# A change to a kernel

A Trainium2 kernel in raw Bass. Each change is traced through the code before it is run; then its result is given, and at the end why.

## The inputs

From the reference program:

~~~python
kernel_name = 'mk_gps_d2_gnn_r16_07cff4'
~~~

The reference program's inputs, by name, type and shape:

~~~text
x: float32 [3125, 256]
src: int32 [50000]
dst: int32 [50000]
L0_gnn_weight: float32 [256, 256]
L0_gnn_attn_l: float32 [4, 64]
L0_gnn_attn_r: float32 [4, 64]
L0_mix_w_qkv: float32 [768, 256, 5]
L0_mix_bn_gamma: float32 [768]
L0_mix_bn_beta: float32 [768]
L0_mix_w_dw: float32 [768, 1, 5]
L0_mix_w_pw: float32 [768, 32, 1]
L0_mix_w_res: float32 [256, 512, 1]
L0_mix_b_res: float32 [256]
L0_ffn_W_gat: float32 [256, 16]
L0_ffn_att_src: float32 [4, 4]
L0_ffn_att_dst: float32 [4, 4]
L0_ffn_b_gat: float32 [16]
L0_ffn_ln_gamma: float32 [16]
L0_ffn_ln_beta: float32 [16]
L0_ffn_W1: float32 [4, 256, 512]
L0_ffn_b1: float32 [4, 512]
L0_ffn_W2: float32 [4, 512, 256]
L0_ffn_b2: float32 [4, 256]
L0_ffn_edge_index: int32 [2, 65536]
L1_gnn_W_w: float32 [256, 256]
L1_gnn_W_b: float32 [256]
L1_gnn_a: float32 [256]
L1_mix_Wq: float32 [256, 256]
L1_mix_bq: float32 [256]
L1_mix_Wk: float32 [256, 256]
L1_mix_bk: float32 [256]
L1_mix_Wv: float32 [256, 256]
L1_mix_bv: float32 [256]
L1_mix_Wo: float32 [256, 256]
L1_mix_bo: float32 [256]
L1_mix_W1: float32 [256, 1024]
L1_mix_b1: float32 [1024]
L1_mix_W2: float32 [1024, 256]
L1_mix_b2: float32 [256]
L1_mix_ln1_g: float32 [256]
L1_mix_ln1_b: float32 [256]
L1_mix_ln2_g: float32 [256]
L1_mix_ln2_b: float32 [256]
L1_ffn_Wr: float32 [256, 8]
L1_ffn_W1s: float32 [256, 1024]
L1_ffn_b1s: float32 [1024]
L1_ffn_W2s: float32 [1024, 256]
L1_ffn_b2s: float32 [256]
L1_ffn_W1p: float32 [8, 256, 1024]
L1_ffn_b1p: float32 [8, 1024]
L1_ffn_W2p: float32 [8, 1024, 256]
L1_ffn_b2p: float32 [8, 256]
~~~

## The kernel

This version passes the check below. Parts that the changes do not touch are left out, as marked.

~~~python
import math
import numpy as np
import concourse.bass as bass
from concourse import mybir
from contextlib import ExitStack
FP32 = mybir.dt.float32
FP16 = mybir.dt.float16
BF16 = mybir.dt.bfloat16
I32 = mybir.dt.int32
ALU = mybir.AluOpType
ACT = mybir.ActivationFunctionType
AX = mybir.AxisListType
N = 3125
P = 125
NT = N // P
D = 256
# ... lines 17 to 19 left out
BIG = 1e30
# ... lines 21 to 35 left out
    def sem(self, name):
        self.sems.append(self.nc.alloc_semaphore(name))
        return self.sems[-1]
    def sb(self, name, shape, dt=FP32):
        return self.scope.enter_context(self.nc.sbuf_tensor(name, shape, dt))
    def dram(self, name, shape, dt=FP32):
        return self.nc.dram_tensor(name, shape, dt).ap()
class Stage:
    def __init__(self, m):
        self.m = m
    def __enter__(self):
        self.outer, self.m.scope = self.m.scope, ExitStack()
        self.sems, self.m.sems = self.m.sems, []
        return self
    def __exit__(self, *a):
        self.m.scope.close()
        self.m.scope = self.outer
        self.m.nc.clear_and_free_semaphores(self.m.sems)
        self.m.nc.all_engine_barrier()
        self.m.sems = self.sems
# ... lines 56 to 60 left out
        lo = self.used
# ... lines 62 to 69 left out
        self.sem, self.all = m.sem(name), 0
# ... lines 71 to 78 left out
    for rows in (slice(0, WHOLE), slice(WHOLE, P)):
# ... lines 80 to 102 left out
    m.XA = m.sb("X", [128, NT * D])
    m.X = m.XA[:P, :]
    m.ident = m.sb("ident", [128, 128])
    m.ps = [m.keep.enter_context(nc.psum_tensor(f"bank{i}", [128, 512], FP32)) for i in range(8)]
# ... lines 107 to 109 left out
        def _(pool):
            pool.memset(m.ident[:, :], 0.0)
            pool.drain()
            pool.affine_select(out=m.ident[:, :], in_=m.ident[:, :], compare_op=ALU.not_equal, fill=1.0,
                               base=0, pattern=[[-1, 128]], channel_multiplier=1)
            pool.drain()
LAG = 3
def turn_tiles(m, block, tag, ready, first=None, product=None):
    turned, moved = m.sem(tag + "_turned"), m.sem(tag + "_moved")
    xt = m.XT[:, :].rearrange("p (k n) -> p k n", k=K2)
    @block.tensor
    def _(pe):
        def body(t, j):
            pe.wait_ge(ready, t + 1)
            pe.wait_ge(moved, t + 1)
            for k in range(K2):
                last = pe.transpose(m.ps[j][:, k * P:(k + 1) * P], m.XN[:, bass.ds(t * D + k * 128, 128)],
                                    m.ident[:P, :P])
            last.then_inc(turned, 1)
            if product is not None and t >= LAG:
                multiply(t - LAG)
        def multiply(t):
            pe.wait_ge(moved, t + 5)
            product.multiply(pe, t)
        tiles_written_out(NT, 4, body)
        if product is not None:
            for t in range(NT - LAG, NT):
                multiply(t)
    @block.scalar
    def _(act):
        act.sem_inc(moved, 4)
        if first is not None:
            first(act)
        def body(t, j):
            act.wait_ge(turned, t + 1)
            act.copy(xt[:, :, at(t, P)],
                     m.ps[j][:, 0:K2 * P].rearrange("p (k n) -> p k n", k=K2)).then_inc(moved, 1)
        if product is None:
            tiles(act, NT, 4, body)
        else:
            product.start(act)
            for t in range(NT + LAG + 1):
                if t < NT:
                    body(t, t % 4)
                if t > LAG:
                    product.keep(act, t - LAG - 1)
# ... lines 156 to 200 left out
            def _(dve):
                tiles(dve, NT, 5, lambda t, j: dve.bn_stats(st[:, at(t, 6)], m.X[:, at(t, D)]))
                dve.drain()
                moments(dve, s3, mean[:, :], var[:, :], tmp[:, :], D).then_inc(var_ready, 1)
                if product is not None:
                    product.prepare(dve)
                dve.wait_ge(std_ready, 1)
                dve.reciprocal(rstd[:, :], var[:, :])
                dve.drain()
                tiles(dve, NT, 5, lambda t, j: dve.tensor_scalar(
                    m.XN[:, at(t, D)], m.X[:, at(t, D)], mean[:, at(t, 1)], rstd[:, at(t, 1)],
                    ALU.subtract, ALU.mult).then_inc(normed, 1))
                if product is not None:
                    product.after(dve)
            if product is not None:
                @block.sync
                def _(sp):
                    product.load(sp)
                    product.store(sp)
                @block.gpsimd
                def _(pool):
                    product.beside(pool, normed)
# ... lines 223 to 226 left out
class Gnn0Nodes:
    H, C = 4, 64
# ... lines 229 to 238 left out
        self.logits = m.sb("g0_logits", [P, NT, 2 * self.H])
# ... lines 240 to 245 left out
        m, H = self.m, self.H
        rows = m.XN[:, :].rearrange("p (t d) -> p t d", d=D)
# ... lines 248 to 255 left out
        w, att, prod, H = self.w, self.att, self.prod, self.H
# ... lines 257 to 282 left out
class Gnn0Edges:
    H, C, PART = 4, 64, 5
    def __init__(self, m, near):
        H, C = self.H, self.C
# ... lines 287 to 295 left out
        self.rows = [m.sem(f"g0_rows{g}") for g in range(self.parts)]
# ... lines 297 to 312 left out
    def logits(self, dve, g):
        ts = self.of(g)
        e, tot = self.e[:, ts, :], self.tot[:, ts]
        dve.wait_ge(self.rows[g], 16 * 2 * self.PART)
        dve.tensor_tensor(e, self.al[:, ts, :], self.near[:, ts, D:], ALU.add)
        dve.drain()
        dve.scalar_tensor_tensor(e, e, 0.01, e, ALU.mult, ALU.max)
        dve.drain()
        dve.tensor_reduce(tot, e, AX.X, ALU.max)
        dve.drain()
        dve.tensor_tensor(e, e, self.heads_wide(g), ALU.subtract).then_inc(self.e_ready, 1)
# ... lines 324 to 328 left out
        m, H, C, ts = self.m, self.H, self.C, self.of(g)
# ... lines 330 to 354 left out
        self.var_ready, self.root, self.ratio, self.logged, self.scaled = (
            m.sem("l0_" + x) for x in ("var_ready", "root", "ratio", "logged", "scaled"))
# ... lines 357 to 445 left out
    turned, moved, made, copied, var_ready, std_ready, affine = (
        m.sem("q0_" + x) for x in ("turned", "moved", "made", "copied", "var_ready", "std_ready", "affine"))
# ... lines 448 to 451 left out
        def _(sp):
            nodes.load(sp)
            edges.load(sp)
            loads(sp, wq[:, :, :], io["w_qkv_t"].rearrange("(k p) o -> p k o", p=128))
            loads(sp, gb[:, 0, :], io["L0_mix_bn_gamma_cols"])
            loads(sp, gb[:, 1, :], io["L0_mix_bn_beta_cols"])
            nodes.store(sp)
        @block.gpsimd
        def _(pool):
            placing.send(pool, 30)
            pool.wait_ge(nodes.w_ready, 1)
            pool.wait_ge(nodes.stored.sem, nodes.stored.all)
            edges.gather(pool)
# ... lines 465 to 565 left out
def mix0_attention(m, routes, placing):
    nc, io = m.nc, m.io
    G = 4
# ... lines 569 to 597 left out
        def _(sp):
            sp.wait_ge(zeroed, 1)
            for a in range(4):
                loads(sp, pw[32 * a:32 * a + 32, :, 32 * a:32 * a + 32],
                      io["w_pw_t"].rearrange("i (j a c) -> i j a c", a=4, c=32)[:, :, a, :])
            loads(sp, dw[:, :], io["w_dw_mid_cols"])
            loads(sp, wres[:, :, :], io["w_res_t"].rearrange("(k p) d -> p k d", p=128))
            loads(sp, bres[:, :], io["L0_mix_b_res"].partition_broadcast(P))
            routes.clear(sp)
        n_loads = 16 * (4 + 3)
        @block.gpsimd
        def _(pool):
            pool.memset(pw[:, :, :], 0.0).then_inc(zeroed, 1)
            placing.send(pool, 128)
# ... lines 612 to 781 left out
        self.tag, self.read, self.cols = tag, read, cols
        self.key_room = m.sb(tag + "_key", [128, read])
        self.other_room = m.sb(tag + "_other", [128, read], I32)
        self.key, self.other = self.key_room[:, 0:cols], self.other_room[:, 0:cols]
# ... lines 786 to 789 left out
        self.m, self.ed = m, ed
# ... lines 791 to 798 left out
    def rows(self):
        return self.table.rearrange("(p c) one -> p (c one)", p=128)
# ... lines 801 to 808 left out
        lo, hi = self.known * BC, blocks * BC
# ... lines 810 to 837 left out
    last = dve.scalar_tensor_tensor(r, q, -float(cols), pos, ALU.mult, ALU.add)
# ... lines 839 to 843 left out
    m.high = m.sb("high", [128, 128])
    m.ones = m.sb("ones", [128, 512])
# ... lines 846 to 873 left out
    def __init__(self, m, ed, key_in, other_in, line_in, sb, H, placing=None):
        self.placing, self.off = placing, 0 if placing is None else placing.BLOCKS
        self.m, self.ed, self.key_in, self.other_in, self.line_in = m, ed, key_in, other_in, line_in
        cols, tag = ed.cols, ed.tag
        self.cols, self.nb = cols, cols // BC
# ... lines 879 to 883 left out
        self.H = H
# ... lines 885 to 891 left out
        self.pick = sb(tag + "_pick", [128, BC, KB])
# ... lines 893 to 905 left out
        self.hi = [halves[:, i * 1024:i * 1024 + 512].rearrange("p (t b) -> p t b", b=KB) for i in range(2)]
        self.lo = [halves[:, i * 1024 + 512:(i + 1) * 1024].rearrange("p (t b) -> p t b", b=KB) for i in range(2)]
# ... lines 908 to 977 left out
        ed, cols = self.ed, self.cols
# ... lines 979 to 1027 left out
        before = self.H3[:, at(t, BC), :]
# ... lines 1029 to 1036 left out
        done = dve.tensor_reduce(self.pos[:, at(t, BC)], self.pick[:, :, :], AX.X, ALU.add)
# ... lines 1038 to 1041 left out
        cols = self.cols
# ... lines 1043 to 1073 left out
        m, ed, cols = self.m, self.ed, self.cols
# ... lines 1075 to 1099 left out
        m, nb = self.m, self.nb
# ... lines 1101 to 1207 left out
        self.m, self.ed, self.key_in, self.other_in, self.line_in = m, ed, key_in, other_in, line_in
        cols, tag = ed.read, ed.tag
        self.cols, self.nb = ed.cols, cols // BC
# ... lines 1211 to 1223 left out
        self.pick = flat_far[:, 1536:1536 + 2 * BC * KB].bitcast(FP32).rearrange("p (c b) -> p c b", b=KB)
# ... lines 1225 to 1228 left out
        self.high, self.rest = ([sb(f"{tag}_{x}{i}", [128, KB], FP16) for i in range(2)] for x in ("high", "rest"))
# ... lines 1230 to 1284 left out
        ed, cols = self.ed, self.ed.read
# ... lines 1286 to 1341 left out
        now, high, rest = self.now[:, :], self.high[t % 2][:, :], self.rest[t % 2][:, :]
# ... lines 1343 to 1361 left out
        nb = self.nb
# ... lines 1363 to 1403 left out
        m, nb = self.m, self.nb
# ... lines 1405 to 1438 left out
        before, kind = divmod(t * self.USES + use - 2, self.USES)
# ... lines 1440 to 1481 left out
        m, cols = self.m, self.cols
# ... lines 1483 to 1504 left out
        nb = self.nb
# ... lines 1506 to 1538 left out
class RowsByProducts:
    BLOCKS, GROUP = 4, 4
    def __init__(self, m, ed, G, W, first, saved, place):
        self.saved = saved
        self.m, self.ed, self.G, self.W, self.first = m, ed, G, W, first
        self.n = self.BLOCKS * BC
        self.lo = ed.cols - self.n
# ... lines 1546 to 1549 left out
        self.turned = [place(f"gp_turned{i}", [128, self.GROUP * 128]) for i in range(2)]
        self.part = [place(f"gp_part{i}", [128, NT * W]) for i in range(2)]
# ... lines 1552 to 1566 left out
        row = lambda n: self.m.row16[:, 0:n].rearrange("p (e two) -> p e two", two=2).unsqueeze(1).broadcast_to((128, BC, n // 2, 2))
# ... lines 1568 to 1571 left out
        b, W = c // BC, self.W
        part = self.part[c % 2]
# ... lines 1574 to 1624 left out
            def _(sp):
                placing.clear(sp)
                s.sync(sp, lambda sp: x_loaded.nodes(sp, m.X[:, :].rearrange("p (t d) -> p t d", d=D),
                                                     m.io["x"].rearrange("(t p) d -> p t d", p=P)))
                sp.wait_ge(x_loaded.sem, x_loaded.all)
            @block.gpsimd
            def _(pool):
                placing.first(pool)
                for t in range(3):
                    placing.learn(pool, s.pos, t + 1)
                    placing.send(pool, BC)
                placing.learn(pool, s.pos, placing.BLOCKS)
                placing.send(pool, 66)
            @block.vector
            def _(dve):
                s.vector(dve)
            @block.tensor
            def _(pe):
                s.tensor(pe)
            @block.scalar
            def _(act):
                s.scalar(act)
def nodes_of(table, lo=0):
# ... lines 1648 to 1650 left out
        self.H = H
# ... lines 1652 to 1654 left out
        self.lo = m.sb(tag + "_lo", [P, NT])
        self.hi = m.sb(tag + "_hi", [P, NT])
        self.has = m.sb(tag + "_has", [P, NT])
class SpreadLogits:
    def __init__(self, m, tag, ed, sp_, table, logits):
        H, cols = sp_.H, ed.cols
        self.m, self.ed, self.sp_, self.table, self.logits = m, ed, sp_, table, logits
# ... lines 1662 to 1669 left out
        self.loads, self.rows, self.back = (Loads(m, tag + x) for x in ("_bounds_loaded", "_rows_placed", "_raw_loaded"))
        self.cleared, self.goal_ready, self.idx_ready, self.own_sem = (
            m.sem(tag + x) for x in ("_cleared", "_goal_ready", "_idx_ready", "_own"))
# ... lines 1673 to 1678 left out
    def clear(self, sp):
        zeros = self.m.zero16[:, 0:512].bitcast(FP32)
        sp.dma_start(self.placed.rearrange("(p a b) h -> p a (b h)", p=128, a=self.ed.cols * self.sp_.H // 256),
                     zeros.unsqueeze(1).broadcast_to((128, self.ed.cols * self.sp_.H // 256, 256))).then_inc(self.cleared, 16)
# ... lines 1683 to 1685 left out
    def first_own(self, pool):
        pool.wait_ge(self.idx_ready, 1)
        pool.indirect_dma_start(out=self.own[:, :], out_offset=None, in_=self.table,
                                in_offset=bass.IndirectOffsetOnAxis(ap=self.first_i[:, :], axis=0)
                                ).then_inc(self.own_sem, 16)
    def place(self, pool, n, kept=None):
        for t in range(self.sent, self.sent + n):
            if kept is not None:
                pool.wait_ge(kept, t + 5)
            pool.indirect_dma_start(out=self.placed,
                                    out_offset=bass.IndirectOffsetOnAxis(ap=self.dst_i[:, t:t + 1], axis=0),
# ... lines 1697 to 1699 left out
    def goals(self, dve):
        sp_, dst, E = self.sp_, self.dst, 128 * self.ed.cols
# ... lines 1702 to 1713 left out
    def positions(self, dve):
        sp_, ed, cols, first = self.sp_, self.ed, self.ed.cols, self.first
# ... lines 1716 to 1718 left out
        dve.drain().then_inc(self.idx_ready, 1)
# ... lines 1720 to 1727 left out
    def spread(self, dve):
        sp_ = self.sp_
        dve.wait_ge(self.back.sem, 16)
# ... lines 1731 to 1735 left out
def join_nodes(m, tag, ed, sp_, H, F, GT, last, result, r_stored, add_nodes, own_e=None, early=None, late=None, then=None):
    nc, cols = m.nc, ed.cols
    HF = H * F
    W = HF + 2 * H
    NG = NT // GT
    per_bank = min(512 // (W + 1), GT)
    in_bank = lambda t: (t // per_bank % 8, t % per_bank * (W + 1))
    with Stage(m):
        early, late = early or m.sb, late or m.sb
        dg = early(tag + "_dg", [128, H + 1, 128])
        mask = early(tag + "_mask", [128, 128])
        neg = early(tag + "_neg", [128, 128])
        a = early(tag + "_a", [128, H, 128])
        wt = dg[:, 0:H, :]
        wtt = a
        row = m.sb(tag + "_row", [128, W + 1])
        node = m.sb(tag + "_node", [128, P])
        final = m.sb(tag + "_final", [128, 1])
# ... lines 1754 to 1761 stand in the diff
         logits_ready, weights) = (m.sem(tag + x) for x in (
             "_dg_ready", "_wide", "_a_ready", "_expd", "_wt_ready", "_turned", "_back", "_summed", "_row_ready", "_carried",
             "_read", "_node_ready", "_idx_ready", "_logits_ready", "_weights"))
        rows = [m.sem(f"{tag}_rows{g}") for g in range(NG)]
        with nc.Block() as block:
            @block.gpsimd
            def _(pool):
                pool.iota(node[:, :], [[1, P]], base=0, channel_multiplier=0,
                          allow_small_or_imprecise_dtypes=True).then_inc(node_ready, 1)
                pool.iota(less[:, :], [[-P, NT]], base=0, channel_multiplier=0,
                          allow_small_or_imprecise_dtypes=True).then_inc(node_ready, 1)
                pool.wait_ge(idx_ready, 1)
                if r_stored is not None:
                    pool.wait_ge(*r_stored)
                for t in range(NT):
                    pool.indirect_dma_start(out=ends[t // GT][:, t % GT, :], out_offset=None, in_=result,
                                            in_offset=bass.IndirectOffsetOnAxis(ap=end_i[:, t:t + 1], axis=0)
                                            ).then_inc(rows[t // GT], 16)
            if then is not None:
                @block.sync
                def _(sp):
                    sp.wait_ge(rows[NG - 1], 16 * GT)
# ... lines 1784 to 1797 stand in the diff
                dve.tensor_tensor(final[0:127, :], m.ps[7][0:127, 0:1], ed.key[0:127, 0:1], ALU.not_equal)
                dve.scalar_tensor_tensor(mask[:, :], m.ps[H][:, 0:128], ed.key[:, 0:1], m.high[:, :], ALU.is_equal, ALU.mult)
                dve.drain()
                dve.tensor_scalar(neg[:, :], mask[:, :], -1.0, BIG, ALU.add, ALU.mult)
                for h in range(H):
                    dve.tensor_tensor(a[:, h, :], m.ps[h][:, 0:128], mask[:, :], ALU.mult)
                dve.drain()
                for h in range(H):
                    dve.tensor_tensor(a[:, h, :], a[:, h, :], neg[:, :], ALU.add)
# ... lines 1807 to 1811 left out
                dve.drain().then_inc(a_ready, 1)
# ... lines 1813 to 1817 left out
                dve.wait_ge(expd, 1)
                for h in range(H):
                    dve.tensor_tensor(wt[:, h, :], wt[:, h, :], mask[:, :], ALU.mult)
                dve.drain().then_inc(wt_ready, 1)
                dve.wait_ge(turned, 1)
                for h in range(H):
                    dve.tensor_copy(wtt[:, h, :], m.ps[h][:, 0:128])
                dve.drain().then_inc(back, 1)
                dve.wait_ge(summed, 1)
                for h in range(H):
                    dve.tensor_copy(row[:, h * F:(h + 1) * F], m.ps[4 + h][:, 0:F])
                    dve.tensor_copy(row[:, HF + h:HF + h + 1], m.ps[4 + h][:, F:F + 1])
                dve.drain().then_inc(row_ready, 1)
# ... lines 1831 to 1837 stand in the diff
                        bank, lo = in_bank(g * GT + j)
                        rc = m.ps[bank][:P, lo:lo + n * (W + 1)].rearrange("p (t w) -> p t w", w=W + 1)
                        use = rc[:, :, W]
                        js = slice(j, j + n)
                        dve.tensor_copy(mc[:, js, :], rc[:, :, HF + H:W])
                        dve.tensor_copy(part[:, js, :], rc[:, :, HF:HF + H])
                        dve.tensor_copy(wc[:, js, :], use.unsqueeze(2).broadcast_to((P, n, H)))
                    dve.drain()
                    dve.tensor_scalar(we[:, :, :], wc[:, :, :], -1.0, BIG, ALU.add, ALU.mult)
                    dve.drain()
                    dve.tensor_tensor(mc[:, :, :], mc[:, :, :], we[:, :, :], ALU.add)
                    dve.wait_ge(rows[g], 16 * GT)
# ... lines 1850 to 1863 left out
                    dve.drain().then_inc(logits_ready, 1)
                    dve.wait_ge(weights, g + 1)
# ... lines 1866 to 1876 left out
                    def carried_row(j):
                        bank, lo = in_bank(g * GT + j)
                        return m.ps[bank][:P, lo:lo + HF]
# ... lines 1880 to 1886 left out
            def _(act):
                act.wait_ge(a_ready, 1)
                act.activation(wt[:, :, :], a[:, :, :], ACT.Exp).then_inc(expd, 1)
                for g in range(NG):
                    act.wait_ge(logits_ready, g + 1)
                    for x in (me, mc) + ((ws,) if own_e is not None else ()):
                        act.activation(x[:, :, :], x[:, :, :], ACT.Exp)
                    act.drain().then_inc(weights, 1)
            @block.tensor
            def _(pe):
                pe.matmul(m.ps[7][0:127, 0:1], m.ident[:, 1:128], ed.key[:, 0:1], start=True, stop=True)
                pe.wait_ge(dg_ready, 1)
                for h in range(H + 1):
                    x = pe.matmul(m.ps[h][:, 0:128], m.ones[:, 0:128], dg[:, h, :], start=True, stop=True)
                x.then_inc(wide, 1)
                pe.wait_ge(wt_ready, 1)
                for h in range(H):
                    x = pe.transpose(m.ps[h][:, 0:128], wt[:, h, :], m.ident[:, :])
                x.then_inc(turned, 1)
                pe.wait_ge(back, 1)
# ... lines 1907 to 1910 left out
                x.then_inc(summed, 1)
                pe.wait_ge(row_ready, 1)
                for t in range(NT):
                    bank, lo = in_bank(t)
                    if t >= 8 * per_bank:
                        pe.wait_ge(read, t - 8 * per_bank + 1)
                    pe.matmul(m.ps[bank][:P, lo:lo + W + 1], pick[:, t, :], row[:, :], start=True, stop=True
                              ).then_inc(carried, 1)
class GatNodes(NodeProduct):
    H, F = 4, 4
    AHEAD = 15
    def __init__(self, m, hg, placing, spots, ex):
        self.placing, self.spots, self.ex = placing, spots, ex
        self.back = m.sb("gn_back", [128, COLS0])
        super().__init__(m, "gn", self.H * self.F + 2 * self.H)
        HF, H = self.H * self.F, self.H
# ... lines 1927 to 1931 left out
        io, HF = self.m.io, self.H * self.F
# ... lines 1933 to 1938 left out
    def store(self, sp):
        m = self.m
        for t in range(0, NT, 5):
            ts = slice(t, t + 5)
# ... lines 1943 to 1955 left out
        w, H, HF = self.w, self.H, self.H * self.F
# ... lines 1957 to 1967 left out
    def rows(self, t):
        return self.hg[:, t, :]
def gat_edges(m, ed, ex, near, arena, next_edges, next_lists, placing):
    nc, io = m.nc, m.io
    H, F, cols = 4, 4, ed.cols
    HF, W = H * F, H * F + 2 * H
    nb = cols // BC
# ... lines 1975 to 1977 left out
    with Stage(m):
        last = m.sb("ge_last", [128, W])
        G = near[:, :].rearrange("p (t w) -> p t w", w=W)
        spread = Spread(m, "ge", ed, H)
        own_e = m.sb("ge_own_e", [P, NT, H])
        result = m.dram("ge_result", [128 * cols, W])
# ... lines 1984 to 2042 left out
                def _(pool):
                    def gather(t):
                        if t >= 2:
                            pool.wait_ge(rows[t % 2], 16 * BC * (t // 2))
                        for c in range(t * BC, (t + 1) * BC):
                            pool.indirect_dma_start(out=G[:, c, 0:HF + H], out_offset=None, in_=m.gat_src,
                                                    in_offset=bass.IndirectOffsetOnAxis(ap=ed.other[:, c:c + 1], axis=0)
                                                    ).then_inc(rows[t % 2], 16)
                    s.place(pool, NT - s.sent)
                    gather(0)
                    s.first_own(pool)
                    for t in range(1, nb - by.BLOCKS):
                        gather(t)
# ... lines 2056 to 2151 left out
                def _(pe):
                    n = 0
                    for i in range(2):
                        ex.tensor_up(pe, 0, i)
                    for q in range(ex.CHUNKS):
                        for j in range(ex.CT):
                            if j < ex.tiles_of(q):
                                ex.tensor_down(pe, q, j)
                                s1.tensor_slot(pe, n)
                                by.tensor_slot(pe, n)
                                n += 1
                            if q + 1 < ex.CHUNKS:
                                ex.tensor_up(pe, q + 1, j)
                                s1.tensor_slot(pe, n)
                                by.tensor_slot(pe, n)
                                n += 1
                    for n in range(n, s1.slots):
                        s1.tensor_slot(pe, n)
                    pe.wait_ge(ex.kept, ex.E * NT)
                    s1.tensor_end(pe)
# ... lines 2172 to 2244 left out
    done = dve.drain()
    if ready is not None:
        done.then_inc(ready, 1)
class Gates0:
    H, E, C = 4, 4, 16
# ... lines 2250 to 2266 left out
        m, H, E, C = self.m, self.H, self.E, self.C
# ... lines 2268 to 2296 left out
        wide = tmp[:, :].unsqueeze(2).broadcast_to((P, NT, E))
# ... lines 2298 to 2313 left out
    def __init__(self, m, tag, F, ring, place=None):
# ... lines 2315 to 2329 left out
class Experts0:
    E, FC, CT = 4, 4, 2
    PER = -(-NT // CT)
# ... lines 2333 to 2340 left out
        self.rows = arena.all[:P, 0:NT * (D + 4)]
# ... lines 2342 to 2344 left out
        self.back = m.sem("x0_back")
# ... lines 2346 to 2425 left out
        self.rows = m.sb(self.tag + "_rows", [128, self.tiles], I32)
# ... lines 2427 to 2429 left out
class Ffn1:
    E, FC, S = 8, FF // 128, TS // 128
    FIRST, GROUP, HERE, B, SCALED = 5, 5, 15, 3, 2
    def __init__(self, m, r):
        self.m, self.r = m, r
        E, FC, S = self.E, self.FC, self.S
# ... lines 2436 to 2443 left out
        self.count, self.before, self.pos, self.pick = (m.sb("x1_" + x, [128, NT, E]) for x in ("count", "before", "pos", "pick"))
        self.need, self.num, self.rest, self.end = (m.sb("x1_" + x, [128, E]) for x in ("need", "num", "rest", "end"))
        self.slot = m.sb("x1_slot_f", [P, 2, NT])
        self.line = m.sb("x1_line", [128, 1])
        self.row = m.sb("x1_row", [128, r.tiles])
# ... lines 2449 to 2469 left out
        self.up, self.acted, self.down, self.read = (m.sem("xs_" + x) for x in ("up", "acted", "down", "read"))
# ... lines 2471 to 2497 left out
            def _(sp):
                self.sync(sp)
            @block.gpsimd
            def _(pool):
                self.gpsimd(pool)
            @block.vector
            def _(dve):
                self.vector(dve)
            @block.scalar
            def _(act):
                self.scalar(act)
            @block.tensor
            def _(pe):
                self.tensor(pe)
# ... lines 2512 to 2884 left out
class NodesBetween:
    H, F = 2, 128
    GROUPS = ((0, 6), (6, 12), (12, 18), (18, 23), (23, 25))
# ... lines 2888 to 2986 left out
    def vector(self, dve):
# ... lines 2988 to 3008 left out
        def norm(g):
            ts = slice(*self.GROUPS[g])
# ... lines 3011 to 3029 left out
        dve.wait_ge(self.ex.back, 32 * self.ex.E)
# ... lines 3031 to 3044 left out
    def scalar(self, act):
# ... lines 3046 to 3054 left out
        act.wait_ge(self.ex.back, 32 * self.ex.E)
        act.wait_ge(self.gates.ready, 1)
        gate(self.FIRST)
        for g, (lo, hi) in enumerate(self.GROUPS):
# ... lines 3059 to 3063 left out
            for t in range(lo, hi):
                act.activation(m.XN[:, t * D:(t + 1) * D], self.x(t), ACT.Identity, bias=self.less[:, t:t + 1],
                               scale=self.rstd[:, t:t + 1]).then_inc(self.normed, 1)
            for t in range(lo, hi):
                act.wait_ge(self.turned, t + 1)
                act.copy(xt[:, :, t * P:(t + 1) * P], self.turned_bank(t).rearrange("p (k n) -> p k n", k=K2)
                         ).then_inc(self.moved, 1)
    def tensor(self, pe):
        m = self.m
        for lo, hi in self.GROUPS:
            for t in range(lo, hi):
# ... lines 3075 to 3079 left out
                last.then_inc(self.turned, 1)
# ... lines 3081 to 3089 left out
def between_layers(m, ex, ed):
    with Stage(m):
        x = NodesBetween(m, ex, ed)
        with m.nc.Block() as block:
            @block.sync
            def _(sp):
                x.sync(sp)
            @block.gpsimd
            def _(pool):
                x.gpsimd(pool)
            @block.vector
            def _(dve):
                x.vector(dve)
            @block.scalar
            def _(act):
                x.scalar(act)
# ... lines 3106 to 3111 stand in the diff
    with Stage(m):
        spread = Spread(m, "he", ed, H)
# ... lines 3114 to 3141 stand in the diff
    def __init__(self, m, hT):
        self.m = m
        self.wq, self.wo = (m.sb("m1_w" + x, [128, K2, D]) for x in "qo")
        self.w1 = m.sb("m1_w1", [128, K2, FF])
        self.w2 = m.sb("m1_w2", [128, FF // 128, D])
        self.bq, self.nbq, self.g1, self.s1 = (m.sb("m1_" + x, [128, K2]) for x in ("bq", "nbq", "g1", "s1"))
        self.b1 = m.sb("m1_b1", [128, FF // 128])
# ... lines 3149 to 3154 left out
        small = Arena(hT, self.WORDS)
# ... lines 3156 to 3180 left out
    def mask(self, pool):
# ... lines 3182 to 3215 left out
    def keys_scalar(self, act):
        for t in range(NT):
            act.wait_ge(self.klow, t + 1)
            act.activation(self.k_low[t % 2][:, :], self.k_low[t % 2][:, :], ACT.Exp).then_inc(self.kexp, 1)
# ... lines 3220 to 3258 left out
def sums_and_mix1(m, ed, spread, result, last):
    nc = m.nc
    H, F, cols = 2, 128, ed.cols
    HF, W = D, D + 2 * H
    FC = FF // 128
    CT = 2
# ... lines 3265 to 3268 left out
    LAST = NT // CT
    assert nb == NT
    own_blocks = lambda c: range(max(2 * c - 1, 0), 2 * c + 1) if c < LAST - 1 else (nb - 3 - (LAST - c),)
    with Stage(m):
# ... lines 3273 to 3279 left out
        top, den = (m.sb("he_" + k, [128, H]) for k in ("top", "den_in"))
# ... lines 3281 to 3296 left out
        with nc.Block() as block:
# ... lines 3298 to 3329 left out
            def _(sp):
                x.load_keys(sp)
                edges.bounds(sp)
                edges.reload(sp)
                x.load(sp)
                for t in range(nb):
                    sp.wait_ge(summed, t + 1)
                    sp.dma_start(result.rearrange("(p t) w -> p t w", p=128)[:, slice(*span(t)), :],
                                 buf[t % R][:, 0:span(t)[1] - t * BC, :]).then_inc(stored[t % R], 16)
                for j in range(R):
                    sp.wait_ge(stored[j], 16 * len(range(j, nb, R)))
# ... lines 3341 to 3422 left out
            def _(act):
# ... lines 3424 to 3433 left out
                def queries(c):
# ... lines 3435 to 3443 left out
                    act.activation(ql[:, :, 0:w], ql[:, :, 0:w], ACT.Exp, scale=-1.0).then_inc(S["q_phi"], 1)
# ... lines 3445 to 3450 left out
                def move(c):
                    w = width(c)
                    act.wait_ge(S["y_turned"], c + 1)
                    for k in range(K2):
                        act.activation(yT(c)[:, k, :], two(m.ps[3], w)[:, k, :], ACT.Identity, bias=x.s1[:, k:k + 1],
                                       scale=x.g1[:, k:k + 1])
                    act.drain().then_inc(S["y_moved"], 1)
# ... lines 3458 to 3471 left out
                for c in range(LAST + 1):
# ... lines 3473 to 3477 left out
                        hidden(c - 1)
                    for t in own_blocks(c)[1:]:
                        weigh(t)
                    root(c, 0, rs[2])
                    if c >= 2:
                        root(c - 2, 1, rs[c % 2])
# ... lines 3484 to 3491 stand in the diff
            @block.vector
            def _(dve):
                def logits(t):
                    j = t % R
                    lo, hi = span(t)
                    v, g = buf[j][:, 0:hi - lo, :], e[j][:, 0:hi - lo, :]
                    mx = v[:, :, HF + H:]
                    dve.wait_ge(rows[j], 16 * (BC * (t // R) + hi - lo))
                    dve.tensor_tensor(g, v[:, :, HF:HF + H], spread.ke[:, lo:hi, :], ALU.add)
# ... lines 3501 to 3506 left out
                    for h in range(H):
                        back = mx[:, ::-1, h]
# ... lines 3509 to 3516 left out
                def sums(t):
# ... lines 3518 to 3538 left out
                    dve.drain().then_inc(summed, 1)
# ... lines 3540 to 3595 left out
                dve.memset(top[:, :], -BIG)
                x.keys_vector(dve, edges.goals_and_positions)
                edges.spread(dve)
                dve.drain()
                for c in range(LAST + 1):
                    reciprocals(c)
                    logits(own_blocks(c)[0])
                    attention(c)
# ... lines 3604 to 3615 stand in the diff
                    if c >= 2:
                        second_norm(c - 2)
                logits(nb - 1)
                second_norm(LAST - 1)
                sums(nb - 1)
                second_variance(LAST)
                second_norm(LAST)
# ... lines 3623 to 3665 left out
def pack_experts(W1, b1, W2, b2):
    E, _, F = W1.shape
# ... lines 3668 to 3692 left out
def kernel(**inputs):
# ... lines 3694 to 3697 left out
    io = {k: nc.dram_tensor("in_" + k, a.shape, mybir.dt.from_np(a.dtype), kind="ExternalInput").ap()
          for k, a in arrays.items()}
    io["out"] = nc.dram_tensor("out", (N, D), FP32, kind="ExternalOutput").ap()
# ... lines 3701 to 3703 left out
~~~

## The check

Each version is built for the chip and then run in the instruction-level simulator with its race detector on. The run must end, and the outputs must be finite and agree with the reference within bounds. A version can fail by a data race, a semaphore race, a deadlock, NaN or inf, wrong values, a read of memory that it has not written, or a refusal by the build. The simulator fills memory that was never written with NaN and refuses most reads of bytes that still belong to an earlier tile. The race detector takes semaphore waits and drains, with what follows from them, as order. Queue order serves between TensorE's matmuls and transposes, except in the row-tile case below; on another engine it does not order a compute instruction's write after an earlier compute instruction's read, whatever the distance. It also counts as data races, when nothing orders them, two engines on one PSUM bank and 32-partition quadrant, reads included; two matmuls from different row tiles of one tiling mode into one bank and quadrant; and two Pool instructions in which different Q7 cores both read or both write the same 16 partitions, the cores being counted from each operand's start partition. A wait on an engine's compute instruction covers its earlier compute instructions. Most reads of SBUF or PSUM bytes last written under another tensor's name are refused, padding included.

## Change 1, to the kernel above

~~~diff
--- before.py
+++ after.py
@@ -1754,8 +1754,8 @@
         less = m.sb(tag + "_less", [128, NT])
         pick = late(tag + "_pick", [128, NT, P])
         end = m.sb(tag + "_end", [P, NT])
-        end_i = m.sb(tag + "_end_i", [P, NT], I32)
-        ends = [late(f"{tag}_re{g}", [P, GT, W]) for g in range(NG)]
+        end_i = m.sb(tag + "_end_i", [128, NT], I32)
+        ends = [late(f"{tag}_re{g}", [128, GT, W]) for g in range(NG)]
         me, mc, mx, we, wc, ws, den, part = (m.sb(tag + x, [P, GT, H]) for x in (
             "_me", "_mc", "_mx", "_we", "_wc", "_ws", "_den", "_part"))
         (dg_ready, wide, a_ready, expd, wt_ready, turned, back, summed, row_ready, carried, read, node_ready, idx_ready,
@@ -1784,14 +1784,15 @@
                     then(sp)
             @block.vector
             def _(dve):
+                dve.memset(end_i[:, :], 0)
                 dve.tensor_scalar(end[:, :], sp_.hi[:, :], -1.0, 0.0, ALU.add, ALU.max)
+                dve.drain()
+                dve.tensor_copy(end_i[:P, :], end[:, :])
+                dve.drain().then_inc(idx_ready, 1)
                 dve.tensor_scalar(dg[:, H, :], m.ident[:, :], ed.key[:, cols - 1:cols], None, ALU.mult)
                 for h in range(H):
                     dve.tensor_scalar(dg[:, h, :], m.ident[:, :], last[:, HF + H + h:HF + H + h + 1], None, ALU.mult)
                 dve.drain().then_inc(dg_ready, 1)
-                dve.tensor_copy(end_i[:, :], end[:, :])
-                dve.memset(final[:, :], 1.0)
-                dve.drain().then_inc(idx_ready, 1)
                 dve.wait_ge(node_ready, 2)
                 dve.tensor_scalar(less[:, :], less[:, :], ed.key[:, 0:1], None, ALU.add)
                 dve.wait_ge(wide, 1)
@@ -1831,7 +1832,7 @@
                 for g in range(NG):
                     ts = slice(g * GT, (g + 1) * GT)
                     has = sp_.has[:, ts].unsqueeze(2).broadcast_to((P, GT, H))
-                    re = ends[g]
+                    re = ends[g][:P, :, :]
                     dve.wait_ge(carried, (g + 1) * GT)
                     for j in range(0, GT, per_bank):
                         n = min(per_bank, GT - j)
@@ -3106,6 +3107,203 @@
             @block.tensor
             def _(pe):
                 x.tensor(pe)
+def join_rows(m, tag, ed, sp_, last, result):
+    nc, cols, H, F = m.nc, ed.cols, sp_.H, 128
+    HF, S = H * F, 2 * H + 1
+    W = HF + 2 * H
+    PARTS = ((0, 10), (10, 20), (20, 25))
+    BANKS, PER = 7, 512 // HF
+    with Stage(m):
+        dg = m.sb(tag + "_dg", [128, H + 1, 128])
+        mask, neg = (m.sb(tag + x, [128, 128]) for x in ("_mask", "_neg"))
+        a = m.sb(tag + "_a", [128, H, 128])
+        wt, wtt = dg[:, 0:H, :], a
+        row = m.sb(tag + "_row", [128, W + 1])
+        node = m.sb(tag + "_node", [128, P])
+        final = m.sb(tag + "_final", [128, 1])
+        less = m.sb(tag + "_less", [128, NT])
+        pick = m.sb(tag + "_pick", [128, NT, P])
+        end = m.sb(tag + "_end", [P, NT])
+        end_i = m.sb(tag + "_end_i", [128, NT], I32)
+        ends = m.sb(tag + "_ends", [128, NT, W])
+        re = ends[:P, :, :]
+        me, mc, mx, we, wc, den, part, nothing = (m.sb(tag + x, [P, NT, H]) for x in (
+            "_me", "_mc", "_mx", "_we", "_wc", "_den", "_part", "_nothing"))
+        none = m.sb(tag + "_none", [P, NT])
+        (dg_ready, wide, a_ready, expd, wt_ready, turned, back, summed, row_ready, small, carried, read, node_ready, idx_ready,
+         logits_ready, weights, scaled, weighed) = (m.sem(tag + x) for x in (
+             "_dg_ready", "_wide", "_a_ready", "_expd", "_wt_ready", "_turned", "_back", "_summed", "_row_ready", "_small",
+             "_carried", "_read", "_node_ready", "_idx_ready", "_logits_ready", "_weights", "_scaled", "_weighed"))
+        rows = [m.sem(f"{tag}_rows{g}") for g in range(len(PARTS))]
+        part_of = lambda t: next(g for g, (lo, hi) in enumerate(PARTS) if lo <= t < hi)
+        smalls = m.ps[7][:P, 0:NT * S].rearrange("p (t s) -> p t s", s=S)
+        carried_row = lambda t: m.ps[t // PER % BANKS][:P, t % PER * HF:(t % PER + 1) * HF]
+        with nc.Block() as block:
+            @block.gpsimd
+            def _(pool):
+                pool.iota(node[:, :], [[1, P]], base=0, channel_multiplier=0,
+                          allow_small_or_imprecise_dtypes=True).then_inc(node_ready, 1)
+                pool.iota(less[:, :], [[-P, NT]], base=0, channel_multiplier=0,
+                          allow_small_or_imprecise_dtypes=True).then_inc(node_ready, 1)
+                pool.wait_ge(idx_ready, 1)
+                for t in range(NT):
+                    pool.indirect_dma_start(out=ends[:, t, :], out_offset=None, in_=result,
+                                            in_offset=bass.IndirectOffsetOnAxis(ap=end_i[:, t:t + 1], axis=0)
+                                            ).then_inc(rows[part_of(t)], 16)
+            @block.vector
+            def _(dve):
+                dve.memset(end_i[:, :], 0)
+                dve.memset(final[:, :], 1.0)
+                dve.tensor_scalar(end[:, :], sp_.hi[:, :], -1.0, 0.0, ALU.add, ALU.max)
+                dve.drain()
+                dve.tensor_copy(end_i[:P, :], end[:, :])
+                dve.drain().then_inc(idx_ready, 1)
+                dve.tensor_scalar(dg[:, H, :], m.ident[:, :], ed.key[:, cols - 1:cols], None, ALU.mult)
+                for h in range(H):
+                    dve.tensor_scalar(dg[:, h, :], m.ident[:, :], last[:, HF + H + h:HF + H + h + 1], None, ALU.mult)
+                dve.drain().then_inc(dg_ready, 1)
+                dve.memset(row[:, W:W + 1], 1.0)
+                dve.wait_ge(node_ready, 2)
+                dve.tensor_scalar(less[:, :], less[:, :], ed.key[:, 0:1], None, ALU.add)
+                dve.wait_ge(wide, 1)
+                dve.tensor_tensor(final[0:127, :], m.ps[7][0:127, 0:1], ed.key[0:127, 0:1], ALU.not_equal)
+                dve.scalar_tensor_tensor(mask[:, :], m.ps[H][:, 0:128], ed.key[:, 0:1], m.high[:, :], ALU.is_equal, ALU.mult)
+                dve.drain()
+                dve.tensor_scalar(neg[:, :], mask[:, :], -1.0, BIG, ALU.add, ALU.mult)
+                for h in range(H):
+                    dve.tensor_tensor(a[:, h, :], m.ps[h][:, 0:128], mask[:, :], ALU.mult)
+                dve.drain()
+                for h in range(H):
+                    dve.tensor_tensor(a[:, h, :], a[:, h, :], neg[:, :], ALU.add)
+                dve.drain()
+                dve.tensor_reduce(row[:, HF + H:W], a[:, :, :], AX.X, ALU.max)
+                dve.drain()
+                for h in range(H):
+                    dve.tensor_scalar(a[:, h, :], a[:, h, :], row[:, HF + H + h:HF + H + h + 1], None, ALU.subtract)
+                dve.drain().then_inc(a_ready, 1)
+                def picks(lo, hi):
+                    for t in range(lo, hi):
+                        dve.tensor_scalar(pick[:, t, :], node[:, :], less[:, t:t + 1], final[:, :], ALU.is_equal, ALU.mult)
+                picks(0, 5)
+                dve.wait_ge(expd, 1)
+                for h in range(H):
+                    dve.tensor_tensor(wt[:, h, :], wt[:, h, :], mask[:, :], ALU.mult)
+                dve.drain().then_inc(wt_ready, 1)
+                picks(5, 11)
+                dve.wait_ge(turned, 1)
+                for h in range(H):
+                    dve.tensor_copy(wtt[:, h, :], m.ps[h][:, 0:128])
+                dve.drain().then_inc(back, 1)
+                picks(11, NT)
+                dve.wait_ge(summed, 1)
+                for h in range(H):
+                    dve.tensor_copy(row[:, h * F:(h + 1) * F], m.ps[4 + h][:, 0:F])
+                    dve.tensor_copy(row[:, HF + h:HF + h + 1], m.ps[4 + h][:, F:F + 1])
+                dve.drain().then_inc(row_ready, 1)
+                has = sp_.has[:, :].unsqueeze(2).broadcast_to((P, NT, H))
+                dve.tensor_scalar(none[:, :], sp_.has[:, :], -1.0, 1.0, ALU.mult, ALU.add)
+                dve.tensor_scalar(nothing[:, :, :], has, -1.0, BIG, ALU.add, ALU.mult)
+                dve.wait_ge(small, 1)
+                dve.tensor_copy(mc[:, :, :], smalls[:, :, H:2 * H])
+                dve.tensor_copy(part[:, :, :], smalls[:, :, 0:H])
+                dve.tensor_copy(wc[:, :, :], smalls[:, :, 2 * H].unsqueeze(2).broadcast_to((P, NT, H)))
+                dve.drain()
+                dve.tensor_scalar(we[:, :, :], wc[:, :, :], -1.0, BIG, ALU.add, ALU.mult)
+                dve.drain()
+                dve.tensor_tensor(mc[:, :, :], mc[:, :, :], we[:, :, :], ALU.add)
+                dve.drain()
+                def logits(g):
+                    ts = slice(*PARTS[g])
+                    n = ts.stop - ts.start
+                    dve.wait_ge(rows[g], 16 * n)
+                    dve.tensor_tensor(me[:, ts, :], re[:, ts, HF + H:W], has[:, ts, :], ALU.mult)
+                    dve.drain()
+                    dve.tensor_tensor(me[:, ts, :], me[:, ts, :], nothing[:, ts, :], ALU.add)
+                    dve.drain()
+                    dve.tensor_tensor(mx[:, ts, :], me[:, ts, :], mc[:, ts, :], ALU.max)
+                    dve.drain()
+                    dve.tensor_tensor(me[:, ts, :], me[:, ts, :], mx[:, ts, :], ALU.subtract)
+                    dve.tensor_tensor(mc[:, ts, :], mc[:, ts, :], mx[:, ts, :], ALU.subtract)
+                    dve.drain().then_inc(logits_ready, 1)
+                def shares(g):
+                    ts = slice(*PARTS[g])
+                    dve.wait_ge(weights, g + 1)
+                    dve.tensor_tensor(we[:, ts, :], me[:, ts, :], has[:, ts, :], ALU.mult)
+                    dve.tensor_tensor(wc[:, ts, :], wc[:, ts, :], mc[:, ts, :], ALU.mult)
+                    dve.drain()
+                    dve.tensor_tensor(den[:, ts, :], re[:, ts, HF:HF + H], we[:, ts, :], ALU.mult)
+                    dve.tensor_tensor(part[:, ts, :], part[:, ts, :], wc[:, ts, :], ALU.mult)
+                    dve.drain()
+                    dve.tensor_tensor(den[:, ts, :], den[:, ts, :], part[:, ts, :], ALU.add)
+                    dve.drain()
+                    dve.tensor_tensor(den[:, ts, :], den[:, ts, :],
+                                      none[:, ts].unsqueeze(2).broadcast_to((P, ts.stop - ts.start, H)), ALU.add)
+                    dve.drain()
+                    dve.reciprocal(den[:, ts, :], den[:, ts, :])
+                    dve.drain()
+                    dve.tensor_tensor(we[:, ts, :], we[:, ts, :], den[:, ts, :], ALU.mult)
+                    dve.drain().then_inc(scaled, 1)
+                    dve.tensor_tensor(wc[:, ts, :], wc[:, ts, :], den[:, ts, :], ALU.mult)
+                    dve.drain()
+                def add_carried(g):
+                    for t in range(*PARTS[g]):
+                        dve.wait_ge(carried, min(t // PER * PER + PER, NT))
+                        for h in range(H):
+                            x = m.X[:, t * D + h * F:t * D + (h + 1) * F]
+                            done = dve.scalar_tensor_tensor(x, carried_row(t)[:, h * F:(h + 1) * F], wc[:, t, h:h + 1], x,
+                                                            ALU.mult, ALU.add)
+                        done.then_inc(read, 1)
+                def add_ends(lo, hi):
+                    x = m.X[:, lo * D:hi * D].rearrange("p (t d) -> p t d", d=D)
+                    dve.wait_ge(weighed, hi)
+                    dve.tensor_tensor(x, x, re[:, lo:hi, 0:HF], ALU.add)
+                for g, (lo, hi) in enumerate(PARTS):
+                    logits(g)
+                    shares(g)
+                    add_carried(g)
+                    dve.drain()
+                    for t in range(lo, hi, 5):
+                        add_ends(t, t + 5)
+            @block.scalar
+            def _(act):
+                act.wait_ge(a_ready, 1)
+                act.activation(wt[:, :, :], a[:, :, :], ACT.Exp).then_inc(expd, 1)
+                for g, (lo, hi) in enumerate(PARTS):
+                    act.wait_ge(logits_ready, g + 1)
+                    for x in (me, mc):
+                        act.activation(x[:, lo:hi, :], x[:, lo:hi, :], ACT.Exp)
+                    act.drain().then_inc(weights, 1)
+                    act.wait_ge(scaled, g + 1)
+                    for t in range(lo, hi):
+                        for h in range(H):
+                            f = re[:, t, h * F:(h + 1) * F]
+                            done = act.activation(f, f, ACT.Copy, scale=we[:, t, h:h + 1])
+                        done.then_inc(weighed, 1)
+            @block.tensor
+            def _(pe):
+                pe.matmul(m.ps[7][0:127, 0:1], m.ident[:, 1:128], ed.key[:, 0:1], start=True, stop=True)
+                pe.wait_ge(dg_ready, 1)
+                for h in range(H + 1):
+                    x = pe.matmul(m.ps[h][:, 0:128], m.ones[:, 0:128], dg[:, h, :], start=True, stop=True)
+                x.then_inc(wide, 1)
+                pe.wait_ge(wt_ready, 1)
+                for h in range(H):
+                    x = pe.transpose(m.ps[h][:, 0:128], wt[:, h, :], m.ident[:, :])
+                x.then_inc(turned, 1)
+                pe.wait_ge(back, 1)
+                for h in range(H):
+                    pe.matmul(m.ps[4 + h][:, 0:F], wtt[:, h, :], last[:, h * F:(h + 1) * F], start=True, stop=True)
+                    x = pe.matmul(m.ps[4 + h][:, F:F + 1], wtt[:, h, :], last[:, HF + h:HF + h + 1],
+                                  start=True, stop=True)
+                x.then_inc(summed, 1)
+                pe.wait_ge(row_ready, 1)
+                for t in range(NT):
+                    x = pe.matmul(m.ps[7][:P, t * S:(t + 1) * S], pick[:, t, :], row[:, HF:], start=True, stop=True)
+                x.then_inc(small, 1)
+                for t in range(NT):
+                    if t >= BANKS * PER:
+                        pe.wait_ge(read, t // PER * PER - BANKS * PER + PER)
+                    pe.matmul(carried_row(t), pick[:, t, :], row[:, 0:HF], start=True, stop=True).then_inc(carried, 1)
 def gnn1_edges_mix1(m, ed):
     H, F, cols = 2, 128, ed.cols
     W = D + 2 * H
@@ -3114,28 +3312,7 @@
         result = m.dram("he_result", [128 * cols, W])
         last = m.sb("he_last", [128, W])
         sums_and_mix1(m, ed, spread, result, last)
-        none = m.sb("he_none", [P, NT])
-        def add_nodes(dve, ts, re, rc, we, wc, den, read):
-            dve.tensor_scalar(none[:, ts], spread.has[:, ts], -1.0, 1.0, ALU.mult, ALU.add)
-            dve.drain()
-            dve.tensor_tensor(den, den, none[:, ts].unsqueeze(2).broadcast_to((P, ts.stop - ts.start, H)), ALU.add)
-            dve.drain()
-            dve.reciprocal(den, den)
-            dve.drain()
-            dve.tensor_tensor(we, we, den, ALU.mult)
-            dve.tensor_tensor(wc, wc, den, ALU.mult)
-            dve.drain()
-            for rows, w in ((re, we), (rc, wc)):
-                for j in range(ts.stop - ts.start):
-                    for h in range(H):
-                        lo = (ts.start + j) * D + h * F
-                        x = m.X[:, lo:lo + F]
-                        done = dve.scalar_tensor_tensor(x, rows(j)[:, h * F:(h + 1) * F], w[:, j, h:h + 1], x,
-                                                        ALU.mult, ALU.add)
-                    if rows is rc:
-                        done.then_inc(read, 1)
-                dve.drain()
-        join_nodes(m, "hj", ed, spread, H, F, 5, last, result, None, add_nodes)
+        join_rows(m, "hj", ed, spread, last, result)
 class Mix1:
     HD = 32
     WORDS = 3980
@@ -3484,8 +3661,8 @@
                     if c < LAST:
                         queries(c + 1)
                 weigh(nb - 2)
+                move(LAST)
                 root(LAST - 1, 1, rs[(LAST - 1) % 2])
-                move(LAST)
                 hidden(LAST)
                 weigh(nb - 1)
                 root(LAST, 1, rs[LAST % 2])
@@ -3604,12 +3781,13 @@
                     for t in own_blocks(c)[1:]:
                         logits(t)
                     sums(own_blocks(c)[0])
+                    if c == LAST:
+                        logits(nb - 2)
                     first_variance(c)
                     for t in own_blocks(c)[1:]:
                         sums(t)
                     first_norm(c)
                     if c == LAST:
-                        logits(nb - 2)
                         sums(nb - 2)
                     if c:
                         second_variance(c - 1)
~~~

### Trace

1. The diff, hunk by hunk.
- Hunk 1: in `join_nodes`, `end_i` and `ends[g]` grow from `P` = 125 to 128 partitions.
- Hunk 2: the vector block gains `memset(end_i)`, a drain, `tensor_copy(end_i[:P, :], end)` and an earlier `idx_ready`. The old `tensor_copy` and `dve.memset(final[:, :], 1.0)` are removed.
- Hunk 3: `re = ends[g][:P, :, :]`.
- Hunk 4: new `join_rows` with H = 2, HF = 256, W = 260, S = 5, PER = 2, BANKS = 7; banks 0 to 7; semaphores `small`, `scaled`, `weighed`, `carried`, `read`, `rows`.
- Hunk 5: the layer-1 call to `join_nodes` is replaced by `join_rows`.
- Hunk 6: ScalarE `move(LAST)` goes before `root(LAST - 1, 1, ...)`.
- Hunk 7: VectorE `logits(nb - 2)` goes before `first_variance(LAST)`.

2. Hunks 1 and 3. The gather writes `ends[t // GT][:, t % GT, :]` with `end_i[:, t:t + 1]`, both now 128 partitions. Rows 125 to 127 of `end_i` are 0 from the memset, a valid row of `result`. The increment stays 16 per gather, so `16 * GT` still counts correctly. `re` keeps its `P` rows. `ends` comes from `late`, whose placement is left out; the bytes per partition do not change.

3. Hunk 2, order on `end_i`. `memset(end_i)` and `tensor_scalar(end...)` are followed by `dve.drain()`, then the copy, then `drain().then_inc(idx_ready, 1)`. Pool waits `idx_ready >= 1`. Both the write after write and the read by Pool are ordered.

4. Hunk 2, the removed `dve.memset(final[:, :], 1.0)`. `final` is `m.sb(tag + "_final", [128, 1])`. The only printed write left in `join_nodes` is `dve.tensor_tensor(final[0:127, :], m.ps[7][0:127, 0:1], ed.key[0:127, 0:1], ALU.not_equal)`. It covers partitions 0 to 126. Who writes partition 127? The new hunk text runs from `def _(dve):` to `dve.wait_ge(wide, 1)` with no memset of `final`. The printed lines after it hold none either. In `join_rows` the same memset is kept, directly after `memset(end_i)`. So in `join_nodes` byte range partition 127 of `final` is no longer written under that name by any printed line.

5. Is partition 127 read? The reader in `join_nodes` falls in lines 1807 to 1817, which are left out. The printed lines still fix its shape: `pick` is `[128, NT, P]`, `node` is `[128, P]`, `less` is `[128, NT]`, and the matmul reads `pick[:, t, :]` and `row[:, :]` over 128 partitions. The new `join_rows` builds `pick[:, t, :]` as `tensor_scalar(pick[:, t, :], node[:, :], less[:, t:t + 1], final[:, :], ALU.is_equal, ALU.mult)`, reading all 128 partitions of `final`. `final` has no other printed use, and a 128-partition `pick` needs a 128-partition scalar. The read of `final[127]` at t = 0 therefore meets bytes never written as `final`. The stage is allocated late, after many earlier stages have freed SBUF, so these bytes either belong to an earlier tensor's name or were never written; the check refuses both.

6. Is `join_nodes` still called? Hunk 5 removes only the "hj" call. The signature keeps `r_stored`, `own_e`, `early`, `late`, `then`, which "hj" did not use. `gat_edges` allocates `last`, `spread`, `own_e` and `result` with H = 4, F = 4, matching those arguments, and the diff edits `join_nodes` rather than deleting it. The call line in `gat_edges` is left out. `gat_edges` belongs to the earlier layer, so this read comes before `sums_and_mix1` and `join_rows`.

7. `join_rows`, build legality. PSUM writes: `m.ps[7][:P, t*5:(t+1)*5]` ends at column 125; `carried_row(t)` ends at column 512. `scalar_tensor_tensor(x, carried_row, wc, x)` has one PSUM tensor input, and all SBUF inputs start at partition 0. `row[:, HF:]` is 5 columns, equal to S. `act.activation(f, f, ACT.Copy, scale=we[:, t, h:h + 1])` uses a pointer scale; the Trainium skill, page "ScalarE activation tables: per-element evaluation and per-set limits", states that Copy gets its own operand handling in the compiler back end, and does not say that a pointer scale is refused. Space: `ends` is 25 × 260 × 4 = 26000 bytes, the same as five tiles of 5 × 260 × 4; the eight small tiles grow from 40 to 200 bytes each. Growth is small.

8. `join_rows`, PSUM. Bank 7: the first matmul carries no increment, but `wide` comes from a later matmul, and VectorE reads it after `wait_ge(wide, 1)`. The small matmuls follow `row_ready`, a drain after that read. VectorE reads `smalls` after `small`; TensorE then writes only banks 0 to 6. Carried rows: t = 0, 1 use bank 0 and VectorE waits `carried >= 2`; t = 13 uses bank 6, waits 14; t = 14 uses bank 0 and TensorE waits `read >= 14 - 14 + 2 = 2`; t = 24 uses bank 12 % 7 = 5, last held by t = 10, 11, and waits `read >= 12`. VectorE for t = 24 waits min(26, 25) = 25. Banks 4 and 5 were read before `row_ready`. No bank is shared without a wait.

9. `join_rows`, VectorE neighbours. `picks(0, 5)` writes `pick` only; `picks(11, NT)` is drained by `row_ready`. `memset(row[:, W])` and the reduce into `row[:, HF+H:W]` touch different columns. `we` is written, drained, read into `mc`, drained, then rewritten in `shares`. `none` and `nothing` are drained before use. `add_carried` writes distinct `x`, then a drain; `add_ends` writes group g's tiles, and the next `logits` drains follow.

10. Cross-engine and deadlock. ScalarE scales `re[:, t, 0:256]` after `scaled >= g + 1`, a drain that follows `rows[g] >= 160, 160, 80`. `add_ends` waits `weighed` 5, 10, ..., 25, and 25 increments exist. Group 1 needs `carried >= 20`; TensorE at t = 18 needs `read >= 6`, given by group 0; t = 24 needs 12, given by group 1. The chain completes.

11. Hunks 6 and 7. `move(LAST)` waits `y_turned >= LAST + 1`, and `logits(nb - 2)` uses slot `t % R`. `R`, `root`, `weigh`, `first_variance` and the loaders are left out, so a deadlock or slot race here cannot be traced from the printed lines.

12. Weighing. `join_rows` closes at every wait traced. Hunks 6 and 7 stay open but run later. The removed memset leaves `final[127]` unwritten in `join_nodes`, and its read happens on every schedule in the earlier layer. The refusal of that read should come before any NaN could spread through `pick` into the carried rows. The forecast is a failure by a read of unwritten or foreign memory.

Verdict before the run: it reads memory that it has not written, or goes out of bounds (chance of passing: 7 in 100).

### Result

The version read memory that it had not written, or went out of bounds.

~~~text
RuntimeError: Attempt to read data for sbuf tensor gj_final (id: 125) accessed memory that's potentially conflicting with
  - ge_dec (line 40, 
~~~

## Trying a fix

Steps 4 and 5 found this fault. The refused tensor `gj_final` is `final` of `join_nodes` under the tag "gj"; `id: 125` is the tensor's id, not a partition, and the message is cut after `ge_dec (line 40,`. The repair must write partition 127 before the `not_equal` write.

~~~diff
--- before.py
+++ after.py
@@ -1786,4 +1786,5 @@
             def _(dve):
                 dve.memset(end_i[:, :], 0)
+                dve.memset(final[:, :], 1.0)
                 dve.tensor_scalar(end[:, :], sp_.hi[:, :], -1.0, 0.0, ALU.add, ALU.max)
                 dve.drain()
~~~

The memset writes all 128 partitions of `final` under its own name, and two drains stand between it and the `not_equal` write to partitions 0 to 126, so partition 127 keeps 1.0. It adds no semaphore, count or space. The risk is a second fault that the early stop hid: the left-out loaders in layer 1, the slots behind `logits(nb - 2)`, or the wider tiles. The traced counts of `join_rows` hold, so a pass is likelier than not. Chance of passing: 88 in 100.

The patched version passed the check.

The pass confirms that the restored memset closes the refused read and that no second fault stops this check; the patched version was not run on a chip. It cures the fault, gives up nothing of the change and adds no wait. The forecast's "two drains" is a miscount: three are printed between the memset and the `not_equal` write. Its "must write partition 127 before the `not_equal` write" is too strict: that order is needed because the memset covers the whole tile and would overwrite the comparison, while partition 127 itself only has to be written before it is read. `join_rows` already has its memset. Hunks 6 and 7 were not tested alone.

## Why change 1 failed

The rule comes from the check: most reads of SBUF or PSUM bytes last written under another tensor's name are refused. The message does not name the reading instruction, and the reader in `join_nodes` is left out. It is likely the `tensor_scalar` that builds `pick`, as in `join_rows`.

In the first passing kernel the `not_equal` write was preceded by a memset of the whole of `final` and a drain, so partition 127 held 1.0.

A chip would likely be harmed too (not run): by the `join_rows` form, row 127 of `pick` would be multiplied by leftover bytes instead of 1.0, and the matmul over 128 partitions would carry that into the result.

The trace in hindsight. Step 4 decided it. Step 5 inferred the reader from `join_rows`, and step 6 inferred the surviving call in `gat_edges`; both lines are left out; the message bears out a read in a `join_nodes` call with another tag than "hj", but not which instruction reads. Step 5's either-or is settled: the message points to another tensor's bytes. The patched version adds only the memset, so the doubts of step 7 (pointer scale on `ACT.Copy`) and step 11 (the moved `move(LAST)` and `logits(nb - 2)`) are settled for the check, though not for the chip.

To carry over. When a change drops a memset, compare the partitions that the remaining writes cover with the tile's full shape. A write to `[0:127, :]` of a 128-partition tile leaves the last partition to that memset.
